# A change to a kernel

A Trainium2 kernel in Tile. Each change is traced through the code before it is run; then its result is given, and at the end why.

## The inputs

From the reference program:

~~~python
kernel_name = 'mk_xattn_ffn_d4_seqx_r8_e29c04'
~~~

The reference program's inputs, by name, type and shape:

~~~text
x: float32 [4, 512, 128]
ctx_1024: float32 [4, 77, 128]
mask_1x1xSxS2_fk1: float32 [1, 1, 512, 77]
mask_BxS2_bk1: bool [4, 77]
L0_xattn_Wq: float32 [128, 128]
L0_xattn_bq: float32 [128]
L0_xattn_Wk: float32 [128, 128]
L0_xattn_bk: float32 [128]
L0_xattn_Wv: float32 [128, 128]
L0_xattn_bv: float32 [128]
L0_xattn_Wo: float32 [128, 128]
L0_xattn_bo: float32 [128]
L0_ffn_gate_w: float32 [8, 128]
L0_ffn_w_up: float32 [8, 256, 128]
L0_ffn_w_down: float32 [8, 128, 256]
L0_ffn_expert_bias: float32 [8]
L1_xattn_Wq: float32 [128, 1024]
L1_xattn_Wkv: float32 [128, 2048]
L1_xattn_Wout: float32 [1024, 128]
L1_xattn_bout: float32 [128]
L1_ffn_gate_w: float32 [8, 128]
L1_ffn_gate_b: float32 [8]
L1_ffn_w1: float32 [8, 512, 128]
L1_ffn_b1: float32 [8, 512]
L1_ffn_w2: float32 [8, 128, 512]
L1_ffn_b2: float32 [8, 128]
L2_xattn_Wq: float32 [128, 1024]
L2_xattn_Wkv: float32 [128, 2048]
L2_xattn_Wo: float32 [1024, 128]
L2_xattn_bo: float32 [128]
L2_ffn_w1_w: float32 [512, 128]
L2_ffn_w1_s: float32 [512]
L2_ffn_w2_w: float32 [512, 128]
L2_ffn_w2_s: float32 [512]
L2_ffn_h1_w: float32 [512, 512]
L2_ffn_h1_s: float32 [512]
L2_ffn_h2_w: float32 [512, 512]
L2_ffn_h2_s: float32 [512]
L2_ffn_w3_w: float32 [128, 512]
L2_ffn_w3_s: float32 [128]
L3_xattn_Wq: float32 [128, 512]
L3_xattn_Wk: float32 [128, 512]
L3_xattn_Wv: float32 [128, 512]
L3_xattn_Wo: float32 [512, 128]
L3_xattn_bo: float32 [128]
L3_ffn_centroids: float32 [8, 128]
L3_ffn_w1: float32 [8, 128, 512]
L3_ffn_b1: float32 [8, 512]
L3_ffn_w2: float32 [8, 512, 128]
L3_ffn_b2: float32 [8, 128]
L3_ffn_gamma: float32 [8, 128]
L3_ffn_beta: float32 [8, 128]
~~~

## The kernel

This version passes the check below.

~~~python
from contextlib import ExitStack
import numpy as np
import concourse.bass as bass
import concourse.tile as tile
from concourse import mybir
from concourse.masks import make_identity
from concourse._compat import with_exitstack
F32 = mybir.dt.float32
F32R = mybir.dt.float32r
F16 = mybir.dt.float16
I32 = mybir.dt.int32
U8 = mybir.dt.uint8
AF = mybir.ActivationFunctionType
ALU = mybir.AluOpType
AX = mybir.AxisListType
P = 128
B, S, D = 4, 512, 128
NI = S // P
NG = B * NI
T = B * S
SK = 77
CK = B * SK
E = 8
HG = 8
GW = HG * SK
NCH = 5
EPS = 1e-5
HID = (256, 512, 0, 512)
TOPK = (2, 1, 0, 1)
TURNS = ("sg", "dg", "sd", "dg")
SCB, TPB, MMB = 2, 2, 2
EV = ("s", "sd", "sd", "sd")
PB = 12
LAG = 2
THEN = 3
ASIDE = 4
QAT = 1
LAST = 2 * D + 1
NT = tuple((k * T - E) // P + E if k else 0 for k in TOPK)
PV = {}
for _name, _n in (("bq", 1), ("bk", 1), ("bv", 1), ("s1", 4), ("s2", 4), ("hs1", 4), ("hs2", 4),
                  ("s3", 1), ("bo", 4), ("gamma", 8), ("beta", 8), ("gws", 24), ("hmasks", 20), ("tokens", 16)):
    PV[_name] = sum(n for _, n in PV.values()), _n
NPV = sum(n for _, n in PV.values())
RV = {}
for _name, _n in (("ebias", 8), ("gate_b", 8)):
    RV[_name] = sum(n for _, n in RV.values()), _n
NRV = sum(n for _, n in RV.values())
@with_exitstack
def tile_four_layers(ctx: ExitStack, tc: tile.TileContext, t: dict, out: bass.AP):
    nc = tc.nc
    PSUM = bass.MemoryType.PSUM
    const = ctx.enter_context(tc.tile_pool(name="const", bufs=1))
    kvp = ctx.enter_context(tc.tile_pool(name="kvp", bufs=1))
    watt = ctx.enter_context(tc.tile_pool(name="watt", bufs=3))
    wffn = ctx.enter_context(tc.tile_pool(name="wffn", bufs=1))
    xp = ctx.enter_context(tc.tile_pool(name="xp", bufs=4))
    xnp = ctx.enter_context(tc.tile_pool(name="xnp", bufs=4))
    small = ctx.enter_context(tc.tile_pool(name="small", bufs=4))
    dram = ctx.enter_context(tc.tile_pool(name="dram", bufs=1, space=bass.MemoryType.DRAM))
    ps_sc = ctx.enter_context(tc.tile_pool(name="ps_sc", bufs=SCB, space=PSUM))
    ps_tp = ctx.enter_context(tc.tile_pool(name="ps_tp", bufs=TPB, space=PSUM))
    ps_mm = ctx.enter_context(tc.tile_pool(name="ps_mm", bufs=MMB, space=PSUM))
    def phase(name):
        return tc.tile_pool(name=name, bufs=2, reuse_waits="tile")
    def psum_sc():
        return ps_sc.tile([P, 2, 512], F32, tag="sc", name="sc")
    def psum_tp():
        return ps_tp.tile([P, 512], F32, tag="tp", name="tp")
    def psum_mm():
        return ps_mm.tile([P, 512], F32, tag="mm", name="mm")
    out_rows = out.rearrange("b s d -> (b s) d")
    xs = []
    ctxT = const.tile([P, CK], F32, name="ctxT")
    pvec = const.tile([P, NPV], F32, name="pvec")
    rvec = const.tile([P, NRV], F32, name="rvec")
    maskneg = const.tile([P, NI, SK], F32, name="maskneg")
    keymask = const.tile([P, CK], U8, name="keymask")
    clip_hi = const.tile([P, B, SK], F32, name="clip_hi")
    half = const.tile([P, 3 * P + 2 * E], F16, name="half")
    ident = const.tile([P, P], F32, name="ident")
    mhalf = const.tile([P, NI], F32, name="mhalf")
    rev = const.tile([P, E], F32, name="rev")
    def load_x(b):
        xb = xp.tile([P, NI, D], F32, tag="x", name="x")
        nc.sync.dma_start(out=xb, in_=t["x"][b].rearrange("(p i) d -> p i d", i=NI))
        xs.append(xb)
    def wa(shape):
        return watt.tile(shape, F32, tag="wa", name="wa")
    def load_wa(name, rows=None):
        src = t[name] if rows is None else t[name].rearrange("(c p) d -> p c d", p=P)
        if isinstance(rows, slice):
            src = src[:, rows, :]
        w = wa(src.shape)
        nc.sync.dma_start(out=w, in_=src)
        return w
    make_identity(nc, ident)
    nc.vector.memset(mhalf, -0.5)
    load_x(0)
    w0 = watt.tile([P, 4 * P], F32, tag="wa", name="wa")
    nc.scalar.dma_start(out=w0, in_=t["l0w"])
    nc.scalar.dma_start(out=ctxT, in_=t["ctxT"])
    l0 = wffn.tile([P, 4 * P + 2 * S + 2 * CK], F32R, tag="w1", name="l0")
    perm = l0[:, : 4 * P].rearrange("p (k c) -> p k c", k=4)
    qh0, ql0 = (l0[:, (1 + k) * S : (2 + k) * S] for k in range(2))
    kTh0, kTl0 = (l0[:, 3 * S + k * CK : 3 * S + (k + 1) * CK] for k in range(2))
    nc.gpsimd.dma_start(out=perm, in_=t["perm"])
    nc.sync.dma_start(out=pvec, in_=t["pvec"])
    nc.scalar.dma_start(out=maskneg, in_=t["mask"].rearrange("(p i) k -> p i k", i=NI))
    for b in range(1, B):
        load_x(b)
    nc.scalar.dma_start(out=half, in_=t["half"])
    nc.scalar.dma_start(out=rvec, in_=t["rvec"].partition_broadcast(P))
    nc.scalar.dma_start(out=keymask, in_=t["keymask"].partition_broadcast(P))
    def pv(name, k=0, n=1):
        a = PV[name][0] + k
        return pvec[:, a : a + n]
    def rv(name):
        a, n = RV[name]
        return rvec[:, a : a + n]
    for e in range(E):
        nc.vector.memset(rev[:, e : e + 1], float(E - e))
    nc.vector.tensor_scalar(maskneg, maskneg, -1.0e9, None, ALU.mult)
    nc.vector.tensor_scalar(clip_hi, keymask.rearrange("p (b k) -> p b k", b=B), 10.0, -5.0,
                            ALU.mult, ALU.add)
    iota, before, ones = (half[:, k * P : (k + 1) * P] for k in range(3))
    before128, upto = half[:E, 3 * P : 3 * P + E], half[:E, 3 * P + E :]
    gws, hmasks, tokens = pv("gws", 0, 3 * E), pv("hmasks", 0, 20), pv("tokens", 0, NG)
    ident16 = const.tile([P, P], F16, name="ident16")
    nc.vector.tensor_copy(ident16, ident)
    def split(hi, lo, src):
        nc.scalar.copy(hi, src)
        nc.vector.tensor_tensor(lo, src, hi.bitcast(F32), ALU.subtract)
    def mm3(ps, lhs, rhs, first=True, last=True):
        (lh, ll), (rh, rl) = lhs, rhs
        nc.tensor.matmul(ps, lhsT=lh, rhs=rh, start=first, stop=False)
        nc.tensor.matmul(ps, lhsT=ll, rhs=rh, start=False, stop=False)
        nc.tensor.matmul(ps, lhsT=lh, rhs=rl, start=False, stop=last)
    def layernorm(src, dst=None):
        if dst is None:
            dst = xnp.tile([P, NI, D], F32, tag="xn", name="xn")
        st = small.tile([P, NI, 6], F32, tag="st", name="st")
        mv = small.tile([P, NI, 2], F32, tag="mv", name="mv")
        rstd = small.tile([P, NI], F32, tag="rstd", name="rstd")
        for i in range(NI):
            nc.vector.bn_stats(st[:, i, :], src[:, i, :])
            nc.vector.bn_aggr(mv[:, i, :], st[:, i, :])
        nc.vector.tensor_scalar(rstd, mv[:, :, 1], EPS, None, ALU.add)
        with tc.high_priority():
            nc.gpsimd.tensor_tensor(rstd, rstd, mhalf, ALU.pow)
        for i in range(NI):
            nc.vector.tensor_scalar(dst[:, i, :], src[:, i, :], mv[:, i, 0:1], rstd[:, i : i + 1],
                                    ALU.subtract, ALU.mult)
        return dst
    def turned(xn):
        tp = psum_tp()
        for i in range(NI):
            nc.tensor.transpose(tp[:, i * P : (i + 1) * P], xn[:, i, :], ident)
        return tp
    def transposed(xn):
        xT = xnp.tile([P, S], F32, tag="xT", name="xT", bufs=2)
        nc.scalar.copy(xT, turned(xn))
        return xT
    def transposed_split(xn):
        tp = turned(xn)
        hi = xnp.tile([P, S], F32R, tag="xTh", name="xTh", bufs=2)
        lo = xnp.tile([P, S], F32R, tag="xTl", name="xTl", bufs=2)
        split(hi, lo, tp)
        return hi, lo
    HEADS = (16, 16, 16, 8)
    def kv_tiles(layer, n, shape):
        at = 1 if layer == 3 else 0
        return [kvp.tile(shape, F32R, tag=f"{n}{g + at}", name=n) for g in range(HEADS[layer] // HG)]
    def head_cols(a, h):
        return a[:, :, (h % HG) * SK : (h % HG + 1) * SK]
    def head_pair(a, h):
        at = (h % HG) * SK
        return a[:, :, at : at + 2 * SK].rearrange("p b (j k) -> p j b k", j=2)
    def by_batch(a):
        return a.rearrange("p (b k) -> p b k", b=B)
    def keys_first(pool):
        kh = kv_tiles(0, "kh", [P, B, GW])
        ps = psum_mm()
        nc.tensor.matmul(ps[:, :CK], lhsT=w0[:, :P], rhs=ctxT, start=True, stop=True)
        kT = pool.tile([P, CK], F32, tag="kT", name="kT", bufs=1)
        hi, lo = kTh0, kTl0
        nc.vector.tensor_scalar(kT, ps[:, :CK], pv("bk"),
                                float(np.float32(1.0) / np.sqrt(np.float32(8.0))), ALU.add, ALU.mult)
        split(hi, lo, kT)
        for g in range(4):
            ps = psum_mm()
            rows = slice(32 * g, 32 * g + 32)
            nc.tensor.matmul(ps[:, :CK], lhsT=perm[rows, 2, :], rhs=hi[rows], start=True, stop=False)
            nc.tensor.matmul(ps[:, :CK], lhsT=perm[rows, 3, :], rhs=lo[rows], start=False, stop=True)
            for j in range(4):
                o, m = head_cols(kh[g // 2], 4 * g + j), hmasks[:, 16 + j : 17 + j]
                if j % 2:
                    nc.vector.tensor_scalar(o, by_batch(ps[:, :CK]), m, None, ALU.mult)
                else:
                    nc.scalar.activation(o, by_batch(ps[:, :CK]), AF.Copy, scale=m)
        return kh
    def keys(layer, pool, wk, wq):
        kh, kl = (kv_tiles(layer, n, [P, B, GW]) for n in ("kh", "kl"))
        for c0 in range(0, HEADS[layer] // 2, 2):
            sc = psum_sc()
            for m in range(2):
                nc.tensor.matmul(sc[:, m, :CK], lhsT=wk[:, (c0 + m) * P : (c0 + m + 1) * P], rhs=ctxT,
                                 start=True, stop=True)
            kT = pool.tile([P, 2, CK], F32, tag="kT", name="kT")
            nc.scalar.mul(kT, sc[:, :, :CK], 0.125)
            for m in range(2):
                sc = psum_sc()
                for j in range(2):
                    rows = slice(64 * j, 64 * j + 64)
                    nc.tensor.matmul(sc[:, j, :CK], lhsT=wq[rows, c0 + m, :], rhs=kT[rows, m, :],
                                     start=True, stop=True)
                h = 2 * (c0 + m)
                split(*(head_pair(a[h // HG], h) for a in (kh, kl)),
                      sc[:, :, :CK].rearrange("p j (b k) -> p j b k", b=B))
        return kh, kl
    def values(layer, pool, wv, wo, room=None):
        vs = []
        turn = [0]
        def copy(o, i):
            turn[0] += 1
            (nc.scalar.copy if turn[0] % 2 else nc.vector.tensor_copy)(o, i)
        for g in range(HEADS[layer] // HG):
            if room is None:
                vT = pool.tile([P, B, GW], F32, tag="vT", name="vT", bufs=1)
            else:
                vT = room[g]()
            if layer == 0:
                wom = wa([P, HG, D])
                nc.gpsimd.tensor_tensor(
                    wom, wo.unsqueeze(1).to_broadcast([P, HG, D]),
                    hmasks[:, g * HG : (g + 1) * HG].unsqueeze(2).to_broadcast([P, HG, D]), ALU.mult)
                if g == 0:
                    sc = psum_sc()
                    nc.tensor.matmul(sc[:, 0, :CK], lhsT=wv, rhs=ctxT, start=True, stop=True)
                    vc = pool.tile([P, CK], F32, tag="vc", name="vc", bufs=1)
                    nc.vector.tensor_scalar(vc, sc[:, 0, :CK], pv("bv"), None, ALU.add)
            for h in range(0, HG, 2):
                if layer and h % 4 == 0:
                    sc = psum_sc()
                    for m in range(2):
                        c = (g * HG + h) // 2 + m
                        nc.tensor.matmul(sc[:, m, :CK], lhsT=wv[:, c * P : (c + 1) * P], rhs=ctxT,
                                         start=True, stop=True)
                    vc = pool.tile([P, 2, CK], F32, tag="kT", name="vc")
                    nc.vector.tensor_copy(vc, sc[:, :, :CK])
                sc = psum_sc()
                for j in range(2):
                    if layer == 0:
                        nc.tensor.matmul(sc[:, j, :CK], lhsT=wom[:, h + j, :], rhs=vc, start=True, stop=True)
                    else:
                        rows = slice(64 * j, 64 * j + 64)
                        nc.tensor.matmul(sc[:, j, :CK], lhsT=wo[rows, (g * HG + h) // 2, :],
                                         rhs=vc[rows, h // 2 % 2, :], start=True, stop=True)
                copy(head_pair(vT, h), sc[:, :, :CK].rearrange("p j (b k) -> p j b k", b=B))
            at = g + (1 if layer == 3 else 0)
            v = kvp.tile([P, B, NCH, D], F32, tag=f"v{at}", name="v")
            for b in range(0, B, 2):
                sc = psum_sc()
                for m in range(2):
                    for c in range(4):
                        nc.tensor.transpose(sc[:, m, c * P : (c + 1) * P],
                                            vT[:, b + m, c * P : (c + 1) * P], ident)
                copy(v[:, b : b + 2, :4, :].rearrange("p b c d -> p b (c d)"), sc)
            rest = GW - 4 * P
            sc = psum_sc()
            for b in range(B):
                nc.tensor.transpose(sc[:rest, 0, b * P : (b + 1) * P], vT[:, b, 4 * P : GW], ident)
            copy(v[:rest, :, 4, :], sc[:rest, 0].rearrange("p (b d) -> p b d", b=B))
            vs.append(v)
        return vs
    def attention(layer, xs, pool, kh, kl, vs, first_xn, then, aside={}):
        ng = HEADS[layer] // HG
        first = layer == 0
        qs, probs, accs = {0: first_xn}, {}, {}
        if first:
            wqh = pool.tile([P, P], F32R, tag="wqh", name="wqh", bufs=1)
            wql = pool.tile([P, P], F32R, tag="wql", name="wql", bufs=1)
            split(wqh, wql, w0[:, 2 * P : 3 * P])
        def normalised(b):
            qs[b] = layernorm(xs[b])
        def queries(b):
            xn = qs[b]
            hi, lo = transposed_split(xn)
            if not first:
                qs[b] = hi, lo
                return
            ps = psum_mm()
            mm3(ps, (wqh, wql), (hi, lo))
            qh, ql = qh0, ql0
            nc.scalar.activation(qh, ps, AF.Identity, bias=pv("bq"))
            nc.vector.scalar_tensor_tensor(ql, ps, pv("bq"), qh.bitcast(F32), ALU.add, ALU.subtract)
            q4 = kvp.tile([P, 4, S], F32R, tag=f"kl{b % 2}", name="q4")
            for g in range(4):
                ps = psum_mm()
                rows = slice(32 * g, 32 * g + 32)
                nc.tensor.matmul(ps, lhsT=perm[rows, 0, :], rhs=qh[rows], start=True, stop=False)
                nc.tensor.matmul(ps, lhsT=perm[rows, 1, :], rhs=ql[rows], start=False, stop=True)
                nc.scalar.copy(q4[:, g, :], ps)
            qs[b] = q4
        def scores(b, g, i, turn):
            sc = psum_sc()
            cols = slice(i * P, (i + 1) * P)
            for j in range(2):
                ks = slice(j * 4 * SK, (j + 1) * 4 * SK)
                o = sc[:, j, : 4 * SK]
                if first:
                    nc.tensor.matmul(o, lhsT=qs[b][:, 2 * g + j, cols], rhs=kh[g][:, b, ks],
                                     start=True, stop=True)
                else:
                    hi, lo = qs[b]
                    mm3(o, (hi[:, cols], lo[:, cols]), (kh[g][:, b, ks], kl[g][:, b, ks]))
            p = pool.tile([P, GW], F32, tag="p", name="p", bufs=PB)
            p3 = p.rearrange("p (h k) -> p h k", k=SK)
            p4 = p.rearrange("p (j h k) -> p j h k", j=2, k=SK)
            src = sc[:, :, : 4 * SK].rearrange("p j (h k) -> p j h k", k=SK)
            sm = small.tile([P, HG], F32, tag="sm", name="sm", bufs=6)
            def wide(v):
                return v.rearrange("p (j h) -> p j h", j=2).unsqueeze(3).to_broadcast([P, 2, 4, SK])
            def exp_by_head(bias=None):
                for h in range(HG):
                    kw = {} if bias is None else {"bias": bias[:, h : h + 1]}
                    nc.scalar.activation(p3[:, h, :], src[:, h // 4, h % 4, :], AF.Exp,
                                         accum_out=sm[:, h : h + 1], **kw)
            if layer == 2:
                for j in range(2):
                    nc.vector.scalar_tensor_tensor(
                        p4[:, j], src[:, j], -5.0,
                        clip_hi[:, b, :].unsqueeze(1).to_broadcast([P, 4, SK]), ALU.max, ALU.min)
                src = p4
                mx = None
            else:
                if turn == "g" and not first:
                    nc.scalar.copy(p.rearrange("p (j c) -> p j c", j=2), sc[:, :, : 4 * SK])
                    src = p4
                if first:
                    nc.vector.tensor_tensor(
                        p4, src, maskneg[:, i, :].unsqueeze(1).unsqueeze(1).to_broadcast([P, 2, 4, SK]),
                        ALU.add)
                    src = p4
                mx = small.tile([P, HG], F32, tag="mx", name="mx", bufs=6)
                nc.vector.tensor_reduce(mx.rearrange("p (j h) -> p j h", j=2), src, AX.X, ALU.max,
                                        negate=True)
            if turn == "s":
                exp_by_head(mx)
            else:
                if mx is not None:
                    (nc.gpsimd if turn == "g" else nc.vector).tensor_tensor(p4, src, wide(mx), ALU.add)
                nc.scalar.activation(p, p, AF.Exp)
                nc.vector.tensor_reduce(sm, p3, AX.X, ALU.add)
            nc.vector.reciprocal(sm, sm)
            nc.gpsimd.tensor_tensor(p4, p4, wide(sm), ALU.mult)
            probs[b, g, i] = p
        def chunk(b, g, c):
            rows = min(P, GW - c * P)
            tp = psum_tp()
            for i in range(NI):
                nc.tensor.transpose(tp[:rows, i * P : (i + 1) * P],
                                    probs[b, g, i][:, c * P : c * P + rows], ident)
            pT = pool.tile([P, S], F32, tag="pT", name="pT", bufs=4)
            if EV[layer][(g * NCH + c) % len(EV[layer])] == "d":
                nc.vector.tensor_copy(pT[:rows], tp[:rows])
            else:
                nc.scalar.copy(pT[:rows], tp[:rows])
            if (g, c) == (0, 0):
                accs[b] = psum_mm()
            nc.tensor.matmul(accs[b], lhsT=vs[g][:rows, b, c, :], rhs=pT[:rows],
                             start=g == c == 0, stop=(g, c) == (ng - 1, NCH - 1))
            if (g, c) == (ng - 1, NCH - 1):
                oT = pool.tile([P, S], F32, tag="oT", name="oT", bufs=1)
                nc.scalar.activation(oT, accs[b], AF.Identity, bias=pv("bo", layer))
                tp = psum_tp()
                for i in range(NI):
                    nc.tensor.transpose(tp[:, i * P : (i + 1) * P], oT[:, i * P : (i + 1) * P], ident)
                nc.vector.tensor_tensor(xs[b], tp.rearrange("p (i d) -> p i d", i=NI), xs[b], ALU.add)
                then[0](b)
                if b == B - 1:
                    then[1](b)
                else:
                    queue.append((now[0] + THEN, then[1], (b,)))
        steps = [(b, g, i) for b in range(B) for g in range(ng) for i in range(NI)]
        queue, now = [], [0]
        queries(0)
        for n, (b, g, i) in enumerate(steps):
            now[0] = n
            if n in aside:
                aside[n]()
            scores(b, g, i, TURNS[layer][n % len(TURNS[layer])])
            if i == NI - 1:
                for c in range(NCH):
                    queue.append((n + LAG + c * NI / NCH, chunk, (b, g, c)))
            if g == ng - 1 and b + 1 < B:
                if i == 0:
                    normalised(b + 1)
                if i == QAT:
                    queries(b + 1)
            queue.sort(key=lambda q: q[0])
            while queue and queue[0][0] <= n:
                _, do, args = queue.pop(0)
                do(*args)
        while queue:
            _, do, args = queue.pop(0)
            do(*args)
    def first_max(pool, v, oh):
        n = v.shape[1]
        shape = [P, n, E]
        top = pool.tile([P, n], F32, tag="top", name="top")
        m = pool.tile([P, n], F32, tag="m", name="m")
        r = pool.tile(shape, F32, tag="r", name="r")
        nc.vector.tensor_reduce(top, v, AX.X, ALU.max)
        nc.vector.tensor_tensor(r, v, top.unsqueeze(2).to_broadcast(shape), ALU.is_equal)
        nc.vector.tensor_tensor(r, r, rev.unsqueeze(1).to_broadcast(shape), ALU.mult)
        nc.vector.tensor_reduce(m, r, AX.X, ALU.max)
        nc.vector.tensor_tensor(oh, r, m.unsqueeze(2).to_broadcast(shape), ALU.is_equal)
        return top
    def sigmoid(o, src):
        nc.scalar.activation(o, src, AF.Exp, scale=-1.0)
        nc.vector.tensor_scalar(o, o, 1.0, None, ALU.add)
        nc.vector.reciprocal(o, o)
    def router(layer, xs):
        width = LAST if layer == 3 else D
        rows_in = dram.tile([T, width], F32, name=f"rows_in{layer}")
        by_batch = rows_in.rearrange("(b p i) d -> b p i d", b=B, p=P)
        logits = small.tile([P, NG, E], F32, tag="logits", name="logits", bufs=1)
        xns, last_rows = {}, {}
        def rows(b):
            xn = layernorm(xs[b])
            xns[b] = xn
            if layer == 3:
                row = xnp.tile([P, NI, LAST], F32, tag="row", name="row", bufs=2)
                layernorm(xn, row[:, :, :D])
                nc.gpsimd.tensor_tensor(row[:, :, D : 2 * D], xn, xs[b], ALU.add)
                last_rows[b] = row
            else:
                nc.sync.dma_start(out=by_batch[b], in_=xn)
        def values(b):
            xT = transposed(xns[b])
            ps = psum_tp()
            mine = ps[:, : NI * E].rearrange("p (i e) -> p i e", i=NI)
            for i in range(NI):
                nc.tensor.matmul(mine[:, i, :], lhsT=xT[:, i * P : (i + 1) * P],
                                 rhs=gws[:, (0, 1, 0, 2)[layer] * E :][:, :E], start=True, stop=True)
            o = logits[:, b * NI : (b + 1) * NI, :]
            if layer == 1:
                nc.vector.tensor_tensor(o, mine, rv("gate_b").unsqueeze(1).to_broadcast([P, NI, E]), ALU.add)
            elif layer == 0:
                nc.scalar.activation(o, mine, AF.Exp, scale=-1.0)
            else:
                nc.scalar.copy(o, mine)
                row = last_rows[b]
                alpha = row[:, :, 2 * D : LAST].rearrange("p i a -> p (i a)")
                nc.vector.tensor_reduce(alpha, o, AX.X, ALU.max)
                sigmoid(alpha, alpha)
                nc.sync.dma_start(out=by_batch[b], in_=row)
        return (rows, values), (rows_in, logits)
    def moe(layer, xs, pool, weights, known, between, afterwards):
        hid, topk, nt = HID[layer], TOPK[layer], NT[layer]
        nch = hid // P
        nu = NG * topk
        rows_in, logits = known
        rows_out = dram.tile([nt * P if topk > 1 else T, D], F32, name=f"rows_out{layer}") if layer < 3 else out_rows
        chosen = pool.tile([P, nu, E], F16, tag="chosen", name="chosen", bufs=1)
        gates = None
        if layer == 0:
            nc.vector.tensor_scalar(logits, logits, 1.0, None, ALU.add)
            score = pool.tile([P, NG, E], F32, tag="score", name="score", bufs=1)
            nc.vector.reciprocal(score, logits)
            nc.vector.tensor_tensor(logits, score, rv("ebias").unsqueeze(1).to_broadcast([P, NG, E]), ALU.add)
            by_k = chosen.rearrange("p (n k) e -> p k n e", k=2)
            for k in range(2):
                first_max(pool, logits, by_k[:, k])
                if k == 0:
                    nc.vector.scalar_tensor_tensor(logits, by_k[:, k], -1.0e30, logits, ALU.mult, ALU.add)
        else:
            first_max(pool, logits, chosen)
        shape = [P, nu, E]
        mine = pool.tile([P, E], F16, tag="mine", name="mine")
        with nc.allow_low_precision("counts of at most 32"):
            nc.vector.tensor_reduce(mine, chosen.rearrange("p u e -> p e u"), AX.X, ALU.add)
        ps = psum_mm()
        nc.tensor.matmul(ps[:E, :1], lhsT=mine, rhs=ones[:, :1], start=True, stop=True)
        tiles_i = pool.tile([E, 1], I32, tag="tiles_i", name="tiles_i")
        tiles = pool.tile([E, 1], F16, tag="tiles", name="tiles")
        nc.vector.tensor_scalar(tiles_i, ps[:E, :1], float(P - 1), None, ALU.add)
        nc.vector.tensor_scalar(tiles_i, tiles_i, 7, None, ALU.logical_shift_right)
        nc.vector.tensor_copy(tiles, tiles_i)
        ps = psum_mm()
        places = ps[:, : nu * E].rearrange("p (u e) -> p u e", u=nu)
        nc.tensor.matmul(places, lhsT=before, rhs=mine.unsqueeze(1).to_broadcast(shape),
                         start=True, stop=False)
        for u in range(nu - 1):
            nc.tensor.matmul(places[:, u + 1 :, :], lhsT=ident16,
                             rhs=chosen[:, u, :].unsqueeze(1).to_broadcast([P, nu - 1 - u, E]),
                             start=False, stop=False)
        spread = pool.tile([E, P], F16, tag="spread", name="spread", bufs=1)
        nc.vector.tensor_copy(spread, tiles.to_broadcast([E, P]))
        nc.tensor.matmul(places, lhsT=spread, rhs=before128.unsqueeze(1).to_broadcast([E, nu, E]),
                         start=False, stop=True)
        at = pool.tile(shape, F32, tag="at", name="at", bufs=1)
        nc.vector.tensor_tensor(at, places, chosen, ALU.mult)
        place_f = pool.tile([P, nu], F32, tag="place_f", name="place_f", bufs=1)
        nc.vector.tensor_reduce(place_f, at, AX.X, ALU.add)
        place = pool.tile([P, nu], I32, tag="place", name="place", bufs=1)
        nc.vector.tensor_copy(place, place_f)
        within_i = pool.tile([P, nu], I32, tag="within_i", name="within_i", bufs=1)
        within = pool.tile([P, nu], F16, tag="within", name="within", bufs=1)
        nc.vector.tensor_scalar(within_i, place, P - 1, None, ALU.bitwise_and)
        nc.vector.tensor_copy(within, within_i)
        tile_i = pool.tile([P, nu], I32, tag="tile_i", name="tile_i", bufs=1)
        tile_of = pool.tile([P, nu], F16, tag="tile_of", name="tile_of", bufs=1)
        nc.vector.tensor_scalar(tile_i, place, 7, None, ALU.logical_shift_right)
        nc.vector.tensor_copy(tile_of, tile_i)
        select = (wffn if layer == 0 else pool).tile([P, nu, P], F16, name="select", bufs=1,
                                                     tag="w1" if layer == 0 else "select")
        in_tile = pool.tile([P, nu, nt], F16, tag="in_tile", name="in_tile", bufs=1)
        nc.vector.tensor_tensor(in_tile, tile_of.unsqueeze(2).to_broadcast([P, nu, nt]),
                                iota[:, :nt].unsqueeze(1).to_broadcast([P, nu, nt]), ALU.is_equal)
        nc.gpsimd.tensor_tensor(in_tile.rearrange("p (n k) t -> p n k t", k=topk),
                                in_tile.rearrange("p (n k) t -> p n k t", k=topk),
                                tokens.unsqueeze(2).unsqueeze(3).to_broadcast([P, NG, topk, nt]), ALU.mult)
        for u in range(0, nu, 8):
            us = slice(u, u + 8)
            nc.vector.tensor_tensor(select[:, us, :], within[:, us].unsqueeze(2).to_broadcast([P, 8, P]),
                                    iota.unsqueeze(1).to_broadcast([P, 8, P]), ALU.is_equal)
        ps = psum_mm()
        for u in range(nu):
            nc.tensor.matmul(ps[:, :nt], lhsT=select[:, u, :], rhs=in_tile[:, u, :],
                             start=u == 0, stop=u == nu - 1)
        get = pool.tile([P, nt], I32, tag="get", name="get", bufs=1)
        nc.vector.tensor_scalar(get, ps[:, :nt], -1.0, 0.0, ALU.add, ALU.max)
        if topk == 1:
            empty = pool.tile([P, nt], F32, tag="empty", name="empty", bufs=1)
            put = pool.tile([P, nt], I32, tag="put", name="put", bufs=1)
            nc.vector.tensor_scalar(empty, ps[:, :nt], 0.0, float(2 * T), ALU.is_equal, ALU.mult)
            nc.vector.scalar_tensor_tensor(put, ps[:, :nt], -1.0, empty, ALU.add, ALU.add)
        ps = psum_mm()
        nc.tensor.matmul(ps[:E, :1], lhsT=upto, rhs=tiles, start=True, stop=True)
        ends = pool.tile([E, 1], F32, tag="ends", name="ends")
        nc.vector.tensor_copy(ends, ps[:E, :1])
        past = pool.tile([E, nt], F16, tag="past", name="past", bufs=1)
        nc.vector.tensor_scalar(past, iota[:E, :nt], ends, None, ALU.is_ge)
        ps = psum_mm()
        nc.tensor.matmul(ps[:1, :nt], lhsT=ones[:E, :1], rhs=past, start=True, stop=True)
        expert = pool.tile([1, nt], I32, tag="expert", name="expert", bufs=1)
        nc.vector.tensor_scalar(expert, ps[:1, :nt], float(E - 1), None, ALU.min)
        between()
        if layer == 0:
            gates = pool.tile([P, 2, NG], F32, tag="gates", name="gates", bufs=1)
            for k in range(2):
                w = pool.tile([P, NG, E], F32, tag="w", name="w")
                nc.gpsimd.tensor_tensor(w, by_k[:, k], score, ALU.mult)
                nc.vector.tensor_reduce(gates[:, k], w, AX.X, ALU.add)
            nc.vector.tensor_tensor(gates, gates, gates, ALU.mult)
        if layer:
            b2s = pool.tile([P, E, D], F32, tag="b2s", name="b2s", bufs=1)
            nc.scalar.dma_start(out=b2s, in_=t[f"l{layer}b2"].rearrange("e d -> (e d)").unsqueeze(0)
                                .partition_broadcast(P))
        w1s, w2s = weights
        def of(w, e, a, b):
            return w[:, bass.ds(e, 1), a:b].rearrange("p a d -> p (a d)")
        def arrive(j):
            e = nc.values_load(expert[:1, j : j + 1], engines=(mybir.EngineType.PE, mybir.EngineType.DVE),
                               min_val=0, max_val=E - 1,
                               skip_runtime_bounds_check_because="the smaller of a count and E - 1")
            xg = pool.tile([P, rows_in.shape[1]], F32, tag="xg", name="xg", bufs=4)
            nc.gpsimd.indirect_dma_start(out=xg, out_offset=None, in_=rows_in[:],
                                         in_offset=bass.IndirectOffsetOnAxis(ap=get[:, j : j + 1], axis=0))
            w1 = pool.tile([P, w1s.shape[2]], F32, tag="w1", name="w1", bufs=3)
            nc.vector.tensor_copy(w1, of(w1s, e, 0, w1s.shape[2]))
            tp = psum_tp()
            nc.tensor.transpose(tp[:, :P], xg[:, :D], ident)
            xT = pool.tile([P, P], F32, tag="xgT", name="xgT", bufs=3)
            if layer == 3:
                nc.vector.tensor_scalar(xT, tp[:, :P], pvec[:, bass.ds(e + PV["gamma"][0], 1)],
                                        pvec[:, bass.ds(e + PV["beta"][0], 1)], ALU.mult, ALU.add)
            else:
                nc.scalar.copy(xT, tp[:, :P])
            return e, w1, xT, xg
        def go_up(e, w1, xT, xg):
            sc = psum_sc()
            up = sc[:, 0, :hid]
            for c in range(nch):
                nc.tensor.matmul(up[:, c * P : (c + 1) * P], lhsT=w1[:, c * P : (c + 1) * P], rhs=xT,
                                 start=True, stop=True)
            h = pool.tile([P, hid], F32, tag="h", name="h")
            if layer == 0:
                r = pool.tile([P, hid], F32, tag="relu", name="relu")
                nc.scalar.activation(r, up, AF.Relu)
                nc.vector.tensor_tensor(h, up, r, ALU.mult)
            else:
                for c in range(nch):
                    cs = slice(c * P, (c + 1) * P)
                    nc.scalar.activation(h[:, cs], up[:, cs], AF.Relu, bias=w1[:, hid + c : hid + c + 1])
            return e, h, xg
        def go_down(j, e, h, xg):
            ps = psum_mm()
            for c in range(nch):
                nc.tensor.matmul(ps[:, :D], lhsT=h[:, c * P : (c + 1) * P], rhs=of(w2s, e, c * D, (c + 1) * D),
                                 start=c == 0, stop=c == nch - 1)
            y = pool.tile([P, D], F32, tag="y", name="y", bufs=3)
            if layer == 0:
                nc.scalar.copy(y, ps[:, :D])
            else:
                nc.vector.tensor_tensor(y, ps[:, :D], b2s[:, bass.ds(e, 1), :].rearrange("p a d -> p (a d)"),
                                        ALU.add)
            if layer == 3:
                nc.vector.scalar_tensor_tensor(y, y, xg[:, 2 * D : LAST], xg[:, D : 2 * D], ALU.mult, ALU.add)
            if topk > 1:
                nc.sync.dma_start(out=rows_out[j * P : (j + 1) * P, :], in_=y)
                return
            put_rows = nc.gpsimd.indirect_dma_start(
                out=rows_out[:], out_offset=bass.IndirectOffsetOnAxis(ap=put[:, j : j + 1], axis=0),
                in_=y, in_offset=None, bounds_check=T - 1, oob_is_err=False)
            tc.declare_no_dep(put_rows.ins, group=f"rows{layer}", reason="each token is in one place only")
            tc.add_to_no_dep_group(f"rows{layer}", put_rows.ins)
        arrived, hidden = {}, {}
        for j in range(-2, nt):
            if j + 2 < nt:
                arrived[j + 2] = arrive(j + 2)
            if 0 <= j + 1 < nt:
                hidden[j + 1] = go_up(*arrived.pop(j + 1))
            if j >= 0:
                go_down(j, *hidden.pop(j))
        afterwards()
        for b in range(B):
            if layer == 1:
                y = pool.tile([P, NI, D], F32, tag="back", name="back", bufs=2)
                nc.sync.dma_start(out=y, in_=rows_out.rearrange("(b p i) d -> b p i d", b=B, p=P)[b])
                nc.vector.tensor_tensor(xs[b], xs[b], y, ALU.add)
            elif layer == 0:
                for i in range(NI):
                    for k in range(topk):
                        y = pool.tile([P, D], F32, tag="back", name="back", bufs=12)
                        u = (b * NI + i) * topk + k
                        nc.gpsimd.indirect_dma_start(
                            out=y, out_offset=None, in_=rows_out[:],
                            in_offset=bass.IndirectOffsetOnAxis(ap=place[:, u : u + 1], axis=0))
                        nc.vector.scalar_tensor_tensor(xs[b][:, i, :], y, gates[:, k, b * NI + i : b * NI + i + 1],
                                                       xs[b][:, i, :], ALU.mult, ALU.add)
    def glu(xs, pool, square, w12, w3):
        win = [kvp.tile([P, 2, 512], F32R, tag=f"k{n}0", name="win") for n in "hl"]
        split(win[0], win[1], w12)
        wout = [pool.tile([P, 4, D], F32R, tag=f"wout{n}", name="wout", bufs=1) for n in "hl"]
        split(wout[0], wout[1], w3)
        def parts(n):
            if n > 1:
                return [pool.tile([P, 4, S], F32R, tag=f"set{n}{m}", name="set", bufs=1) for m in "hl"]
            return [kvp.tile([P, 4, S], F32R, tag=(("kh1", "kl1"), ("v0", "v1"))[n][m], name="set")
                    for m in range(2)]
        def put(to, c, value):
            nc.vector.tensor_copy(to[0][:, c, :], value)
            nc.gpsimd.tensor_tensor(to[1][:, c, :], value, to[0][:, c, :].bitcast(F32), ALU.subtract)
        def enter(b, to):
            xT = transposed_split(layernorm(xs[b]))
            for c in range(4):
                ps = psum_sc()
                for k in range(2):
                    cs = slice(c * P, (c + 1) * P)
                    mm3(ps[:, k, :], (win[0][:, k, cs], win[1][:, k, cs]), xT)
                a = pool.tile([P, S], F32, tag="a", name="a")
                nc.scalar.activation(a, ps[:, 0, :], AF.Silu, scale=pv("s1", c))
                h = pool.tile([P, S], F32, tag="h", name="h", bufs=3)
                nc.vector.scalar_tensor_tensor(h, ps[:, 1, :], pv("s2", c), a, ALU.mult, ALU.mult)
                put(to, c, h)
            return to
        def middle(k, of, to):
            for c in range(4):
                ps = psum_mm()
                cs = slice(c * P, (c + 1) * P)
                for j in range(4):
                    mm3(ps, (square[k][:, 0, j, cs], square[k][:, 1, j, cs]), (of[0][:, j, :], of[1][:, j, :]),
                        first=j == 0, last=j == 3)
                h = pool.tile([P, S], F32, tag="h", name="h", bufs=3)
                nc.scalar.activation(h, ps, AF.Gelu, scale=pv(f"hs{k + 1}", c))
                put(to, c, h)
            return to
        def leave(b, of):
            ps = psum_mm()
            for j in range(4):
                mm3(ps, (wout[0][:, j, :], wout[1][:, j, :]), (of[0][:, j, :], of[1][:, j, :]),
                    first=j == 0, last=j == 3)
            y = pool.tile([P, S], F32, tag="h", name="y", bufs=3)
            nc.vector.tensor_scalar(y, ps, pv("s3"), None, ALU.mult)
            tp = psum_tp()
            for i in range(NI):
                nc.tensor.transpose(tp[:, i * P : (i + 1) * P], y[:, i * P : (i + 1) * P], ident)
            nc.vector.tensor_tensor(xs[b], tp.rearrange("p (i d) -> p i d", i=NI), xs[b], ALU.add)
        for b0, (s0, s1, s2, s3) in ((0, (0, 1, 2, 3)), (2, (2, 3, 0, 1))):
            hs = [enter(b0, parts(s0)), enter(b0 + 1, parts(s1))]
            hs = [middle(0, hs[0], parts(s2)), middle(0, hs[1], parts(s3))]
            hs = [middle(1, hs[0], parts(s0)), middle(1, hs[1], parts(s1))]
            for j in (0, 1):
                leave(b0 + j, hs[j])
    def load_experts(layer):
        hid = HID[layer]
        if layer == 0:
            w = wffn.tile([P, E, 2 * hid], F32, tag="w2", name="w2")
            w1, w2 = w[:, :, :hid], w[:, :, hid:]
        else:
            w1 = wffn.tile([P, E, hid + hid // P], F32, tag="w1", name="w1")
            w2 = wffn.tile([P, E, hid], F32, tag="w2", name="w2")
        for e in range(E):
            nc.sync.dma_start(out=w1[:, e, :], in_=t[f"l{layer}w1"][e])
        for e in range(E):
            nc.sync.dma_start(out=w2[:, e, :], in_=t[f"l{layer}w2"][e])
        return w1, w2
    experts = load_experts(0)
    kl = vs = None
    def keys_next(layer, pool):
        inner = HEADS[layer] * 64
        wk = load_wa(f"l{layer}wk")
        wq = load_wa(f"l{layer}wqT", rows=True)
        return keys(layer, pool, wk, wq)
    def values_next(layer, pool):
        inner = HEADS[layer] * 64
        wv = load_wa(f"l{layer}wv")
        wo = load_wa(f"l{layer}wo", rows=True)
        return values(layer, pool, wv, wo)
    for layer in range(4):
        take, known = router(layer, xs) if TOPK[layer] else ((lambda b: None,) * 2, None)
        with phase(f"attention{layer}") as pool:
            if layer == 0:
                xn = layernorm(xs[0])
                kh = keys_first(pool)
                room = [lambda tag=tag: kvp.tile([P, B, GW], F32, tag=tag, name="vT") for tag in ("v1", "kl1")]
                vs = values(0, pool, w0[:, P : 2 * P], w0[:, 3 * P :], room)
                attention(0, xs, pool, kh, None, vs, xn, take)
            else:
                aside = {}
                if layer != 2:
                    experts = load_experts(layer)
                else:
                    square = [wffn.tile([P, 2, 4, 512], F32R, tag=f"w{k + 1}", name="square") for k in range(2)]
                    def get_square(k, c0):
                        w = load_wa(f"l2h{k + 1}", slice(c0, c0 + 2))
                        for c in (0, 1):
                            hi, lo = (square[k][:, m, c0 + c, :] for m in range(2))
                            nc.scalar.copy(hi, w[:, c, :])
                            nc.gpsimd.tensor_tensor(lo, w[:, c, :], hi.bitcast(F32), ALU.subtract)
                    aside = {ASIDE + 2 * n: (lambda k=n // 2, c0=n % 2 * 2: get_square(k, c0)) for n in range(4)}
                attention(layer, xs, pool, kh, kl, vs, layernorm(xs[0]), take, aside)
                if layer == 2:
                    w12 = load_wa("l2w12")
                    w3 = load_wa("l2w3", rows=True)
        if DEV_STOP == 2 * layer + 1:
            break
        if layer == 2:
            with phase("glu") as pool:
                glu(xs, pool, square, w12, w3)
            with phase("pre3") as pool:
                kh, kl = keys_next(3, pool)
                vs = values_next(3, pool)
        else:
            with phase(f"experts{layer}") as pool:
                def between():
                    nonlocal kh, kl
                    if layer < 3:
                        kh, kl = keys_next(layer + 1, pool)
                def afterwards():
                    nonlocal vs
                    if layer < 3:
                        vs = values_next(layer + 1, pool)
                moe(layer, xs, pool, experts, known, between, afterwards)
        if DEV_STOP == 2 * layer + 2:
            break
    if DEV_STOP < 8:
        for b in range(B):
            nc.sync.dma_start(out=out[b].rearrange("(p i) d -> p i d", i=NI), in_=xs[b])
DEV_STOP = 8
TCKW = {"schedule_with_timeline_sim": True}
def _patterns():
    perm = np.zeros((P, 4, P), np.float32)
    for kind, parts in enumerate(((0, 2), (1, 3), (0, 1), (2, 3))):
        for r in range(P):
            for part in parts:
                perm[r, kind, r % 32 // 8 * 32 + part * 8 + r % 8] = 1.0
    r = np.arange(P)
    hmasks = np.concatenate([r[:, None] // 8 == np.arange(16), r[:, None] // 32 == np.arange(4)], axis=1)
    lower = r[:, None] < r
    half = np.concatenate([np.tile(r, (P, 1)), lower, np.ones((P, P)), 128 * lower[:, :E], r[:, None] <= r[:E]],
                          axis=1)
    n = np.arange(NG)
    tokens = n // NI * S + r[:, None] * NI + n % NI + 1
    return perm, half.astype(np.float16), hmasks.astype(np.float32), tokens.astype(np.float32)
def _laid_out(a):
    def columns(v):
        return v.reshape(-1, P).T
    def in_rows(w):
        e, n, d = w.shape
        return w.reshape(e, n // P, P, d).transpose(0, 2, 1, 3).reshape(e, P, -1)
    def bias(b):
        return b.reshape(E, -1, P).transpose(0, 2, 1)
    perm, half, hmasks, tokens = _patterns()
    pvec = [
        columns(a["L0_xattn_bq"]), columns(a["L0_xattn_bk"]), columns(a["L0_xattn_bv"]),
        columns(a["L2_ffn_w1_s"]), columns(a["L2_ffn_w2_s"]),
        columns(a["L2_ffn_h1_s"]), columns(a["L2_ffn_h2_s"]), columns(a["L2_ffn_w3_s"]),
        columns(a["L0_xattn_bo"]), columns(a["L1_xattn_bout"]), columns(a["L2_xattn_bo"]), columns(a["L3_xattn_bo"]),
        a["L3_ffn_gamma"].T, a["L3_ffn_beta"].T,
        a["L0_ffn_gate_w"].T, a["L1_ffn_gate_w"].T, a["L3_ffn_centroids"].T, hmasks, tokens,
    ]
    rvec = [
        a["L0_ffn_expert_bias"], a["L1_ffn_gate_b"],
    ]
    return {
        "perm": perm, "half": half,
        "x": a["x"],
        "ctxT": a["ctx_1024"].reshape(CK, D).T,
        "mask": a["mask_1x1xSxS2_fk1"].reshape(S, SK),
        "keymask": a["mask_BxS2_bk1"].reshape(1, CK),
        "pvec": np.concatenate(pvec, axis=1),
        "rvec": np.concatenate(rvec).reshape(1, NRV),
        "l0w": np.concatenate([a["L0_xattn_Wk"], a["L0_xattn_Wv"], a["L0_xattn_Wq"], a["L0_xattn_Wo"]], axis=1),
        "l1wqT": a["L1_xattn_Wq"].T, "l1wk": a["L1_xattn_Wkv"][:, :1024], "l1wv": a["L1_xattn_Wkv"][:, 1024:],
        "l1wo": a["L1_xattn_Wout"],
        "l2wqT": a["L2_xattn_Wq"].T, "l2wk": a["L2_xattn_Wkv"][:, :1024], "l2wv": a["L2_xattn_Wkv"][:, 1024:],
        "l2wo": a["L2_xattn_Wo"],
        "l3wqT": a["L3_xattn_Wq"].T, "l3wk": a["L3_xattn_Wk"], "l3wv": a["L3_xattn_Wv"], "l3wo": a["L3_xattn_Wo"],
        "l0w1": a["L0_ffn_w_up"].transpose(0, 2, 1), "l0w2": in_rows(a["L0_ffn_w_down"].transpose(0, 2, 1)),
        "l1w1": np.concatenate([a["L1_ffn_w1"].transpose(0, 2, 1), bias(a["L1_ffn_b1"])], axis=2),
        "l1w2": in_rows(a["L1_ffn_w2"].transpose(0, 2, 1)),
        "l3w1": np.concatenate([a["L3_ffn_w1"], bias(a["L3_ffn_b1"])], axis=2), "l3w2": in_rows(a["L3_ffn_w2"]),
        "l1b2": a["L1_ffn_b2"], "l3b2": a["L3_ffn_b2"],
        "l2w12": np.stack([a["L2_ffn_w1_w"].T, a["L2_ffn_w2_w"].T], axis=1),
        "l2w3": a["L2_ffn_w3_w"].T,
        "l2h1": a["L2_ffn_h1_w"].T, "l2h2": a["L2_ffn_h2_w"].T,
    }
def kernel(**inputs):
    import concourse.bacc as bacc
    from concourse.bass_utils import run_bass_kernel_spmd
    given = _laid_out({k: np.asarray(v) for k, v in inputs.items()})
    nc = bacc.Bacc("TRN2", target_bir_lowering=False, num_devices=1)
    arrays, args = {}, {}
    for name, a in given.items():
        a = np.ascontiguousarray(a)
        arrays[f"in_{name}_dram"] = a
        args[name] = nc.dram_tensor(f"in_{name}_dram", a.shape, mybir.dt.from_np(a.dtype),
                                    kind="ExternalInput").ap()
    out = nc.dram_tensor("out_dram", (B, S, D), F32, kind="ExternalOutput").ap()
    with tile.TileContext(nc, schedule_with_timeline_sim=True) as tc:
        tile_four_layers(tc, args, out)
    r = run_bass_kernel_spmd(nc, [arrays], core_ids=[0])
    return r.results[0]["out_dram"]
~~~

## The check

Each version is built for the chip and then run in the instruction-level simulator with its race detector on. The run must end, and the outputs must be finite and agree with the reference within bounds. A version can fail by a data race, a semaphore race, a deadlock, NaN or inf, wrong values, a read of memory that it has not written, or a refusal by the build. The simulator fills memory that was never written with NaN and refuses most reads of bytes that still belong to an earlier tile. Tile gives a tile its slot at its first write; tiles of one tag take their slots in the order in which the code first writes them, while other ready work may be reordered; a deadlock over slots is found when the kernel is built. The race detector takes semaphore waits and drains, with what follows from them, as order. Queue order serves between TensorE's matmuls and transposes, except in the row-tile case below; on another engine it does not order a compute instruction's write after an earlier compute instruction's read, whatever the distance. It also counts as data races, when nothing orders them, two engines on one PSUM bank and 32-partition quadrant, reads included; two matmuls from different row tiles of one tiling mode into one bank and quadrant; and two Pool instructions in which different Q7 cores both read or both write the same 16 partitions, the cores being counted from each operand's start partition. A wait on an engine's compute instruction covers its earlier compute instructions. Most reads of SBUF or PSUM bytes last written under another tensor's name are refused, padding included.

## Change 1, to the kernel above

~~~diff
--- before.py
+++ after.py
@@ -27,9 +27,9 @@
 EPS = 1e-5
 HID = (256, 512, 0, 512)
 TOPK = (2, 1, 0, 1)
-TURNS = ("sg", "dg", "sd", "dg")
+TURNS = ("sggd", "sgd", "sd", "sgd")
 SCB, TPB, MMB = 2, 2, 2
-EV = ("s", "sd", "sd", "sd")
+EV = ("s", "sd", "ssd", "sd")
 PB = 12
 LAG = 2
 THEN = 3
@@ -131,10 +131,11 @@
     def split(hi, lo, src):
         nc.scalar.copy(hi, src)
         nc.vector.tensor_tensor(lo, src, hi.bitcast(F32), ALU.subtract)
-    def mm3(ps, lhs, rhs, first=True, last=True):
+    def mm3(ps, lhs, rhs, first=True, last=True, exact=False):
         (lh, ll), (rh, rl) = lhs, rhs
         nc.tensor.matmul(ps, lhsT=lh, rhs=rh, start=first, stop=False)
-        nc.tensor.matmul(ps, lhsT=ll, rhs=rh, start=False, stop=False)
+        if not exact:
+            nc.tensor.matmul(ps, lhsT=ll, rhs=rh, start=False, stop=False)
         nc.tensor.matmul(ps, lhsT=lh, rhs=rl, start=False, stop=last)
     def layernorm(src, dst=None):
         if dst is None:
@@ -641,11 +642,20 @@
                             in_offset=bass.IndirectOffsetOnAxis(ap=place[:, u : u + 1], axis=0))
                         nc.vector.scalar_tensor_tensor(xs[b][:, i, :], y, gates[:, k, b * NI + i : b * NI + i + 1],
                                                        xs[b][:, i, :], ALU.mult, ALU.add)
-    def glu(xs, pool, square, w12, w3):
+    def glu(xs, pool, square, w12, w3, largest):
         win = [kvp.tile([P, 2, 512], F32R, tag=f"k{n}0", name="win") for n in "hl"]
         split(win[0], win[1], w12)
         wout = [pool.tile([P, 4, D], F32R, tag=f"wout{n}", name="wout", bufs=1) for n in "hl"]
         split(wout[0], wout[1], w3)
+        for n, lo in ((4, win[1]), (5, wout[1])):
+            nc.vector.tensor_reduce(largest[:, n : n + 1], lo.bitcast(F32), AX.XY, ALU.max, apply_absolute_value=True)
+        some = small.tile([P, 1], F16, tag="some", name="some", bufs=1)
+        nc.vector.tensor_reduce(largest[:, 6:], largest[:, :6], AX.X, ALU.max)
+        nc.vector.tensor_scalar(some, largest[:, 6:], 0.0, None, ALU.not_equal)
+        ps = psum_mm()
+        nc.tensor.matmul(ps[:1, :1], lhsT=some, rhs=ones[:, :1], start=True, stop=True)
+        flag = small.tile([1, 1], I32, tag="flag", name="flag", bufs=1)
+        nc.vector.tensor_copy(flag, ps[:1, :1])
         def parts(n):
             if n > 1:
                 return [pool.tile([P, 4, S], F32R, tag=f"set{n}{m}", name="set", bufs=1) for m in "hl"]
@@ -654,47 +664,54 @@
         def put(to, c, value):
             nc.vector.tensor_copy(to[0][:, c, :], value)
             nc.gpsimd.tensor_tensor(to[1][:, c, :], value, to[0][:, c, :].bitcast(F32), ALU.subtract)
-        def enter(b, to):
+        def enter(b, to, exact=False):
             xT = transposed_split(layernorm(xs[b]))
             for c in range(4):
                 ps = psum_sc()
                 for k in range(2):
                     cs = slice(c * P, (c + 1) * P)
-                    mm3(ps[:, k, :], (win[0][:, k, cs], win[1][:, k, cs]), xT)
+                    mm3(ps[:, k, :], (win[0][:, k, cs], win[1][:, k, cs]), xT, exact=exact)
                 a = pool.tile([P, S], F32, tag="a", name="a")
                 nc.scalar.activation(a, ps[:, 0, :], AF.Silu, scale=pv("s1", c))
                 h = pool.tile([P, S], F32, tag="h", name="h", bufs=3)
                 nc.vector.scalar_tensor_tensor(h, ps[:, 1, :], pv("s2", c), a, ALU.mult, ALU.mult)
                 put(to, c, h)
             return to
-        def middle(k, of, to):
+        def middle(k, of, to, exact):
             for c in range(4):
                 ps = psum_mm()
                 cs = slice(c * P, (c + 1) * P)
                 for j in range(4):
                     mm3(ps, (square[k][:, 0, j, cs], square[k][:, 1, j, cs]), (of[0][:, j, :], of[1][:, j, :]),
-                        first=j == 0, last=j == 3)
+                        first=j == 0, last=j == 3, exact=exact)
                 h = pool.tile([P, S], F32, tag="h", name="h", bufs=3)
                 nc.scalar.activation(h, ps, AF.Gelu, scale=pv(f"hs{k + 1}", c))
                 put(to, c, h)
             return to
-        def leave(b, of):
+        def leave(b, of, exact):
             ps = psum_mm()
             for j in range(4):
                 mm3(ps, (wout[0][:, j, :], wout[1][:, j, :]), (of[0][:, j, :], of[1][:, j, :]),
-                    first=j == 0, last=j == 3)
+                    first=j == 0, last=j == 3, exact=exact)
             y = pool.tile([P, S], F32, tag="h", name="y", bufs=3)
             nc.vector.tensor_scalar(y, ps, pv("s3"), None, ALU.mult)
             tp = psum_tp()
             for i in range(NI):
                 nc.tensor.transpose(tp[:, i * P : (i + 1) * P], y[:, i * P : (i + 1) * P], ident)
             nc.vector.tensor_tensor(xs[b], tp.rearrange("p (i d) -> p i d", i=NI), xs[b], ALU.add)
-        for b0, (s0, s1, s2, s3) in ((0, (0, 1, 2, 3)), (2, (2, 3, 0, 1))):
-            hs = [enter(b0, parts(s0)), enter(b0 + 1, parts(s1))]
-            hs = [middle(0, hs[0], parts(s2)), middle(0, hs[1], parts(s3))]
-            hs = [middle(1, hs[0], parts(s0)), middle(1, hs[1], parts(s1))]
-            for j in (0, 1):
-                leave(b0 + j, hs[j])
+        started = [enter(b, parts(b)) for b in (0, 1)]
+        def rest(exact):
+            for b0, (s0, s1, s2, s3) in ((0, (0, 1, 2, 3)), (2, (2, 3, 0, 1))):
+                hs = [enter(b0 + j, parts((s0, s1)[j]), exact) if b0 else started[j] for j in (0, 1)]
+                hs = [middle(0, hs[0], parts(s2), exact), middle(0, hs[1], parts(s3), exact)]
+                hs = [middle(1, hs[0], parts(s0), exact), middle(1, hs[1], parts(s1), exact)]
+                for j in (0, 1):
+                    leave(b0 + j, hs[j], exact)
+        parted = nc.values_load(flag[:1, :1], min_val=0, max_val=P, skip_runtime_bounds_check_because="a count")
+        with tc.If(parted == 0) as either:
+            rest(True)
+        with either.Else():
+            rest(False)
     def load_experts(layer):
         hid = HID[layer]
         if layer == 0:
@@ -741,6 +758,10 @@
                             hi, lo = (square[k][:, m, c0 + c, :] for m in range(2))
                             nc.scalar.copy(hi, w[:, c, :])
                             nc.gpsimd.tensor_tensor(lo, w[:, c, :], hi.bitcast(F32), ALU.subtract)
+                        nc.vector.tensor_reduce(largest[:, 2 * k + c0 // 2 :][:, :1],
+                                                square[k][:, 1, c0 : c0 + 2, :].bitcast(F32), AX.XY, ALU.max,
+                                                apply_absolute_value=True)
+                    largest = small.tile([P, 7], F32, tag="largest", name="largest", bufs=1)
                     aside = {ASIDE + 2 * n: (lambda k=n // 2, c0=n % 2 * 2: get_square(k, c0)) for n in range(4)}
                 attention(layer, xs, pool, kh, kl, vs, layernorm(xs[0]), take, aside)
                 if layer == 2:
@@ -750,7 +771,7 @@
             break
         if layer == 2:
             with phase("glu") as pool:
-                glu(xs, pool, square, w12, w3)
+                glu(xs, pool, square, w12, w3, largest)
             with phase("pre3") as pool:
                 kh, kl = keys_next(3, pool)
                 vs = values_next(3, pool)
~~~

### Trace

1. Inventory of the diff.
   - Constants: `TURNS` gets periods 4, 3, 2 and 3; `EV[2]` becomes "ssd". These choose engines for tiles tagged "p" and "pT".
   - `mm3` gains `exact`, which drops the middle matmul.
   - `glu` gains `largest`, two reduces into columns 4 and 5, a reduce into column 6, `some` [P,1] F16, a 1x1 matmul in tag "mm", and `flag` [1,1] I32.
   - `enter`, `middle` and `leave` pass `exact` on.
   - The loop becomes `started` (two `enter` calls) plus `rest(exact)`, traced twice: under `tc.If(parted == 0)` and under `either.Else()`. Tags touched: kvp "kh1", "kl1", "v0", "v1"; pool "set2h" to "set3l".
   - `get_square` gains a reduce into one `largest` column; `largest` is a [P,7] F32 tile; the `glu` call passes it.

2. `TURNS`. Does a new "g" turn put a PSUM operand on GpSimd, which has no PSUM port? In layer 0, n = 0..3 gives s, g, g, d. For "g" with `first`, the VectorE mask add writes `p4` and sets `src = p4`, so `(nc.gpsimd ...).tensor_tensor(p4, src, wide(mx), ALU.add)` sees SBUF only. In layers 1 and 3, n = 1 is "g" and `nc.scalar.copy(p.rearrange(...), sc...)` comes first, then `src = p4`. Layer 2 keeps "sd". The last step of layer 0, n = 31, has 31 % 4 = 3, "d". Operands are legal.

3. `EV[2] = "ssd"`. The index is `(g * NCH + c) % 3`; for g=0, c=0..4 it gives s, s, d, s, s, and g=1, c=4 gives 9 % 3 = 0, s. Both arms write `pT[:rows]`, so the same bytes are written before the matmul reads them.

4. `mm3` with `exact=True`. First matmul `start=first`, the last `stop=last`; the opening and closing flags remain on instructions still issued. The dropped product is `ll` times `rh`, and `ll` is all zero when the flag is 0. Its value is then exactly zero, so the sums agree.

5. `largest`: who writes columns 0..6 before they are read? `get_square(k, c0)` with (0,0), (0,2), (1,0), (1,2) writes columns 2k + c0//2 = 0, 1, 2, 3, at steps n = 4, 6, 8, 10. Layer 2 has 4 x 2 x 4 = 32 steps, so all four run. `glu` writes 4 and 5, then `largest[:, 6:]` from `[:, :6]`. Every column is covered. The name is bound before `attention` calls the closures. Each reduce into columns 0..5 takes [P,2,512] or [P,4,128] over XY, giving one value per partition; `apply_absolute_value` prevents a negative residue from hiding.

6. The flag. `some` is 0 or 1 in F16, matmul with `ones[:, :1]` F16 counts up to 128, exact in fp32, and `tensor_copy` to I32 reads PSUM on VectorE, which is legal. `flag` is 4 bytes, `largest` 28 bytes: small growth. `values_load` over `flag[:1, :1]` is bounded by P = 128, which holds the count.

7. Slots of the sets before the branch. `parts(0)` gives kvp tiles tagged "kh1" and "kl1"; `parts(1)` gives "v0" and "v1". `kvp` has `bufs=1`, so each tag has one slot. `started = [enter(b, parts(b)) for b in (0, 1)]` writes these four tiles once, outside both branches. Call them K0 (kh1/kl1) and V0 (v0/v1).

8. Trace of `rest(True)`, first trip, b0 = 0, (s0..s3) = (0,1,2,3). `hs = started`. `middle(0, hs[0], parts(2), ...)` reads K0 and writes set2; `middle(0, hs[1], parts(3), ...)` reads V0 and writes set3. Then `middle(1, hs[0], parts(s0), exact)` with s0 = 0 asks kvp for fresh tiles under "kh1" and "kl1", call them K1, and writes them by `put`. `parts(1)` likewise makes V1 under "v0" and "v1". K1's first write needs K0's only slot, hence K0's release.

9. Is K0's last access already past at that point? In the If branch, `middle(0, hs[0], ...)` was its last read. But `rest(False)` runs the same Python afterwards with the same `started[j]`, so instructions in the Else block also read K0 and V0. Both traces are real instructions in the kernel even though only one runs on the device. A tile has one release, which depends on all its accessors, and so includes the reads traced under Else.

10. The cycle. K1's first write, inside the If block, waits for K0's release. K0's release waits for the matmuls in the Else block. The Else must directly follow its If, and each block is scheduled as a unit whose instructions cannot be interleaved with those outside. So the Else reads cannot be pulled ahead of K1's write. Nor is there a second slot: `bufs=1`, and these tags have no override in `parts`. The same holds for "kl1", "v0" and "v1".

11. Does another reading avoid the cycle, such as `enter` inside the branch? For b0 = 2 it does: `enter(b0 + j, parts(...), exact) if b0` makes new tiles in each branch. For b0 = 0 it takes `started[j]`, so the earlier tiles are shared. An exclusive-branch rule that releases a tile separately per branch would be needed; no printed line gives one to this kernel.

12. Do the second trip and the pool tags add another cycle? With b0 = 2, sets 2 and 3 are reallocated in "set2h" and so on; their earlier tiles are read only in the same branch. The Else tiles of those tags then follow If tiles whose readers are all earlier. `win`, `wout` and `square` are read in both branches but never replaced inside either. `xs[b]` is updated in place and keeps its slot. Only the four kvp tags of `started` are caught.

13. Weighing. The arithmetic, the flag and the new operands hold. The shared `started` tiles do not: a one-slot tag is rewritten in If while the displaced tile still has readers in Else. It depends on no run-time value or timing and is met while the scheduler places the If block, before simulation. The forecast is a slot deadlock at build, with some room for branch-wise release that the printed lines do not show.

Verdict before the run: it deadlocks (chance of passing: 10 in 100).

### Result

The version deadlocked.

~~~text
DeadlockException: Deadlock detected!
Tile set_6614 (needed by I-6627, InstTensorCopy from kernel.py::665) is waiting for a slot of tag 'kh1' of pool 'kvp' (bufs=1); all of that tag's slots are held by set_6336.
Tile h_6664 (needed by I-6665, InstActivation from kernel.py::688) is waiting for a slot of tag 'h' (without tag= or offset=, a tile's tag is its name) of pool 'glu' (bufs=3); all of that tag's slots are held by h_6625, h_6638, h_6651.
Tile mm_6683 (needed by I-6684, InstMatmult from kernel.py::136) is waiting for a slot of tag 'mm' (without tag= or offset=, a tile's tag is its name) of pool 'ps_mm' (bufs=2); all of that tag's slots are held by mm_6655, mm_6670.
If the tiles on a line above must be live at the same time, raise bufs= for their tag or give some of them another tag.
  line 865, in kernel: with tile.TileContext(nc, schedule_with_timeline_sim=True) as tc:
~~~

## Trying a fix

Steps 9 and 10 found it: `set_6614`, tag 'kh1', `bufs=1`, waits on `set_6336` from `started`, still read under Else; the 'h' and 'mm' lines likely follow. Sets 0 and 1 need one tile each, rewritten in place; this keeps `started` before the branch without more space.

~~~diff
--- before.py
+++ after.py
@@ -701,9 +701,11 @@
             nc.vector.tensor_tensor(xs[b], tp.rearrange("p (i d) -> p i d", i=NI), xs[b], ALU.add)
         started = [enter(b, parts(b)) for b in (0, 1)]
+        def room(n):
+            return parts(n) if n > 1 else started[n]
         def rest(exact):
             for b0, (s0, s1, s2, s3) in ((0, (0, 1, 2, 3)), (2, (2, 3, 0, 1))):
                 hs = [enter(b0 + j, parts((s0, s1)[j]), exact) if b0 else started[j] for j in (0, 1)]
-                hs = [middle(0, hs[0], parts(s2), exact), middle(0, hs[1], parts(s3), exact)]
-                hs = [middle(1, hs[0], parts(s0), exact), middle(1, hs[1], parts(s1), exact)]
+                hs = [middle(0, hs[0], room(s2), exact), middle(0, hs[1], room(s3), exact)]
+                hs = [middle(1, hs[0], room(s0), exact), middle(1, hs[1], room(s1), exact)]
                 for j in (0, 1):
                     leave(b0 + j, hs[j], exact)
~~~

No tile of 'kh1', 'kl1', 'v0' or 'v1' is first written inside a branch, so no slot waits on Else readers. Each `middle` reads one set and writes another, so access order protects the in-place bytes, and no space is added. The risk is that Else reads of `started` are traced after If writes to the same tiles and must still wait for `enter`; `xs` already has that read-and-update pattern in both branches, so a pass is more likely. Chance of passing: 77 in 100.

The patched version passed the check.

The pass confirms that the build now finds slots for every tile, and that the form of `rest` which the flag chose gave values within bounds in the simulator. One run takes only one of the two blocks, and the output does not show which, so the pass does not show both forms at work; it was not run on a chip. The patch cures the fault for the check and keeps `started` ahead of the branch and both forms of `rest`. One wording is off: "Sets 0 and 1 need one tile each" should read two, a high and a low half.

## Why change 1 failed

A tile's release depends on all its accessors, and instructions outside an If or Else block cannot be interleaved with those inside. A reader traced under Else therefore keeps the slot occupied for the whole If. Before the change, `parts` was called in one unbranched sequence, in which every read of the old tile came before the first write of its successor.

On a chip. The build stops while the instructions are being ordered, so no program exists and nothing reaches a chip.

The trace in hindsight. The forecast was right, and steps 8 to 10 decided it.

The failing run settles the doubt of step 11: the two exclusive branches did not release the shared tile separately. Step 10 extends the cycle to "kl1", "v0" and "v1" by the same lines, though the message does not name those tags.

The patched version bears out step 12. It still makes new tiles for sets 2 and 3 inside both branches, and these find their slots. It also keeps the lines of steps 2 to 6, and no second fault showed.

To carry over. When straight-line code is traced twice under If and Else, list each tile filled before the branch and read in the If, in the Else or later, and check that no new tile first written in the If or the Else needs its slot. Reads traced in the Else hold the old tile's slot throughout the If, so such a tag needs another free slot or the same tile rewritten in place, unless the new tile gets another tag or the old one is filled inside each branch instead. A new tile in the Else can take the slot of a tile used only in that Else once the old tile's last read, in program order, is past.
